# A change to a kernel

A Trainium2 kernel in raw Bass. Each change is traced through the code before it is run; then its result is given, and at the end why.

## The inputs

From the reference program:

~~~python
kernel_name = 'mk_conv_preact_d2_conv_nchw256_r2_2fc7af'
~~~

The reference program's inputs, by name, type and shape:

~~~text
x: float32 [4, 128, 48, 48]
L0_conv_w_offset: float32 [27, 128, 3, 3]
L0_conv_b_offset: float32 [27]
L0_conv_w_conv: float32 [128, 128, 3, 3]
L0_conv_b_conv: float32 [128]
L0_conv_gamma: float32 [128]
L0_conv_beta: float32 [128]
L1_conv_weight: float32 [128, 128, 3, 3]
L1_conv_bias: float32 [128]
~~~

## The kernel

This version passes the check below. Parts that the changes do not touch are left out, as marked.

~~~python
import concourse.bass as bass
from concourse import mybir
from contextlib import ExitStack
F32 = mybir.dt.float32
I32 = mybir.dt.int32
ALU = mybir.AluOpType
ACT = mybir.ActivationFunctionType
P = 128
B, H, W = 4, 48, 48
HW = H * W
TAPS = 9
PW = W + 2
TILES = 3
CP = TILES * P
ROWS = CP // W
CHUNKS = HW // CP
ALL = B * CHUNKS
GROUP = 4
EPS = 1e-5
SIDE = H + 1
TABLE = SIDE * SIDE
ROUND = 12582912.0
NEWTON = 3
RSTEPS = 4 + 2 * NEWTON
LERPS = 3 * TILES
STEPS = 16
SHORT_STEPS = 13
BY_TILE = (ALL - 1,)
LERP = 3
def items(c):
    if c in BY_TILE:
        return [(k, (t,)) for t in range(TILES) for k in range(TAPS)]
    return [(k, tuple(range(TILES))) for k in range(TAPS)]
def first_item(c):
    return sum(len(items(i)) for i in range(c))
def tiles_before(c, i):
    return c * TAPS * TILES + sum(len(tiles) for _, tiles in items(c)[:i])
def last_use(c, k, tiles):
    return max(i for i, (tap, ts) in enumerate(items(c)) if tap == k and set(ts) & set(tiles))
def part_count(c):
    return c + (2 if 0 in BY_TILE else 1)
def pos_step(part):
    return (0, SHORT_STEPS)[part] + 1 if 0 in BY_TILE and part < 2 else (SHORT_STEPS if 0 in BY_TILE else 0) + (part - (0 in BY_TILE)) * STEPS + 1
def landed(c, i):
    k, tiles = items(c)[i]
    return 16 * (c * TILES + max(tiles) + 1)
BANDS = 4
BR = H // BANDS
BP = BR * W
HB = BP // 2
HALF = W // 2
XN_PARTS = 2
BAND_ORDER = (1, 0, 3, 2)
MIX = 4
def build(nc, x_d, tab_d, woff_d, wconv_d, w1_d, boff_d, par_d, grid_d, out_d):
    with ExitStack() as ctx:
        def sb(name, shape, dt=F32):
            return ctx.enter_context(nc.sbuf_tensor(name, shape, dt))
        def ps(name):
            return ctx.enter_context(nc.psum_tensor(name, [P, 512], F32))
        def sem(name):
            return ctx.enter_context(nc.semaphore(name))
# ... lines 63 to 77 left out
        params = sb("params", [P, 4])
# ... lines 79 to 82 left out
        mask = sb("mask", [P, TILES, 9])
# ... lines 84 to 99 left out
        dev = sb("dev", [P, 2])
        gscale = sb("gscale", [P, 2 * B])
        gshift = sb("gshift", [P, 2 * B, 17])
        ost = sb("ost", [P, ALL + 1, 6])
        last_stats = sb("last_stats", [P, 9])
        omv = sb("omv", [P, 2])
        wz = sb("wz", [P, TILES, 9])
        rq = sb("rq", [P, 4])
        eps = sb("eps", [P, 1])
        std = sb("std", [P, 2 * B + 1])
        bna = sb("bna", [P, 4])
        OMT = ps("OMT")
        VU = ps("VU")
        TP = (ps("TP0"), ps("TP1"))
        CO = (ps("CO0"), ps("CO1"))
        PA = (ps("PA0"), ps("PA1"))
        OM, OT, ST = OMT[0:27, 0:CP], OMT[:, CP:CP + 96], OMT[:, 500:502]
        VT, UT = VU[0:9, 0:CP], VU[0:9, CP:CP + P]
        MX = ((OMT, VU, *TP), (*CO, *PA))
        x0a_in, x0b_in = sem("x0a_in"), sem("x0b_in")
        xr_in = [sem(f"x{b}_in") for b in range(1, B)]
        wo_in = sem("wo_in")
        gr_in = sem("gr_in")
        wc_in = sem("wc_in")
        w1_in = sem("w1_in")
        consts = sem("consts")
# ... lines 126 to 130 left out
        xn_ready = sem("xn_ready")
# ... lines 132 to 137 left out
        mask_ready = sem("mask_ready")
        idx_ready = sem("idx_ready")
        wt_ready = sem("wt_ready")
# ... lines 141 to 148 left out
        conved = sem("conved")
        out_copied = sem("out_copied")
        index_step = sem("index_step")
        rsqrt_step = sem("rsqrt_step")
        bn_terms = sem("bn_terms")
        warm = sem("warm")
        std_ready = sem("std_ready")
        inv_ready = sem("inv_ready")
        bn_ready = sem("bn_ready")
        w_mixed = sem("w_mixed")
        relued = sem("relued")
# ... lines 160 to 168 left out
        block = ctx.enter_context(nc.Block())
        def interior(t, row, rows):
            return t[:, row:row + rows, 1:1 + W]
        def scale_of(n):
            return gscale[:, n:n + 1]
        def shift_of(n):
            return gshift[:, n, 8:9]
        def rows_of(t, start, n):
            return t[:, start:start + n].rearrange("p (r w) -> p r w", w=W)
        def co_bank(c, t):
            return CO[(c + t) % 2] if c == ALL - 1 else CO[c % 2]
        def add_band(eng, b, j):
            s = b * HW + j * BP
            return eng.tensor_tensor(x[:, s:s + BP], x[:, s:s + BP], o[:, s:s + BP], ALU.add)
        def mix(eng, b, h, m):
            first, rows = (0, BR + 2) if h == 0 else (h * BR + 2, BR)
            src = xn[:, b * PW + first:b * PW + first + rows, :]
            d0, d2 = src[:, :, 0:W:2], src[:, :, 2:PW:2]
            d1, d3 = src[:, :, 1:W:2], src[:, :, 3:PW:2]
            p, q, op = ((d0, d2, ALU.subtract), (d1, d2, ALU.add), (d2, d1, ALU.subtract), (d1, d3, ALU.subtract))[m]
            return eng.tensor_tensor(mixed[:, m, first:first + rows, :], p, q, op)
        @block.sync
        def _(sp):
            sp.dma_start(x[:, 0:HW // 2], x_d[:, 0, 0:HW // 2]).then_inc(x0a_in, 16)
            sp.dma_start(x[:, HW // 2:HW], x_d[:, 0, HW // 2:]).then_inc(x0b_in, 16)
            sp.dma_start(woff[:], woff_d).then_inc(wo_in, 16)
            sp.dma_start(boff[:], boff_d).then_inc(wo_in, 16)
            sp.dma_start(grid[:], grid_d).then_inc(gr_in, 16)
            sp.dma_start(wconv[:], wconv_d).then_inc(wc_in, 16)
            sp.dma_start(params[:], par_d).then_inc(wc_in, 16)
            for b in range(1, B):
                if b > 1:
                    sp.wait_ge(xr_in[b - 2], 16)
                sp.dma_start(x[:, b * HW:(b + 1) * HW], x_d[:, b]).then_inc(xr_in[b - 1], 16)
            sp.dma_start(w1[:], w1_d).then_inc(w1_in, 16)
            for n in range(B * BANDS):
                sp.wait_ge(finished, 2 * n + 2)
                sp.dma_start(out_d[:, n * BP:(n + 1) * BP], x[:, n * BP:(n + 1) * BP]).then_inc(stored, 16)
            sp.wait_ge(stored, 16 * B * BANDS)
        @block.gpsimd
        def _(pl):
            xn4 = xn[:].rearrange("p (b r) w -> p b r w", b=B)
            pl.memset(wz[:], 0.0).then_inc(consts, 1)
            pl.memset(eps[:], EPS).then_inc(consts, 1)
            pl.memset(last_stats[:, 0:1], float(B * HW - P)).then_inc(consts, 1)
            pl.memset(gshift[:], 0.0).then_inc(consts, 1)
            pl.memset(gavg[:], 1.0 / GROUP).then_inc(consts, 1)
            pl.memset(ident[:], 0.0).then_inc(consts, 1)
            gv = gavg[:].rearrange("p (a b) -> p a b", b=GROUP)
            pl.wait_ge(consts, 5)
            pl.affine_select(out=gv, in_=gv, compare_op=ALU.is_ge, fill=0.0, base=0,
                             pattern=[[-GROUP, P // GROUP], [0, GROUP]], channel_multiplier=1).then_inc(consts, 1)
            pl.wait_ge(consts, 7)
            pl.affine_select(out=gv, in_=gv, compare_op=ALU.is_ge, fill=0.0, base=GROUP - 1,
                             pattern=[[GROUP, P // GROUP], [0, GROUP]], channel_multiplier=-1).then_inc(consts, 1)
            pl.affine_select(out=ident[:], in_=ident[:], compare_op=ALU.not_equal, fill=1.0, base=0,
                             pattern=[[-1, P]], channel_multiplier=1).then_inc(consts, 1)
            pl.memset(xn4[:, :, 0:PW:PW - 1, :], 0.0).then_inc(consts, 1)
            pl.memset(xn4[:, :, 1:1 + H, 0:PW:PW - 1], 0.0).then_inc(consts, 1)
            for c in range(ALL):
                pl.wait_ge(idx_ready, 1 if c == 0 else part_count(c))
                for i, (k, tiles) in enumerate(items(c)):
                    if c in BY_TILE and tiles[0]:
                        if c == 0 and tiles[0] == 1 and k == 0:
                            pl.wait_ge(idx_ready, 2)
                        pl.wait_ge(lerped, tiles_before(c, i - TAPS + 1) * LERP)
                    elif c:
                        pl.wait_ge(lerped, tiles_before(c - 1, last_use(c - 1, k, tiles) + 1) * LERP)
                    for t in tiles:
                        pl.indirect_dma_start(
                            out=g[:, k, t].rearrange("p q c -> p (q c)"), out_offset=None, in_=tab_d,
                            in_offset=bass.IndirectOffsetOnAxis(ap=idx[:, c % 2, t, k:k + 1], axis=0),
                        ).then_inc(gathered[k], 16)
            def add(b):
                for j in range(0, BANDS, 2):
                    pl.wait_ge(relued, b * BANDS + (BAND_ORDER.index(j) + 1))
                    add_band(pl, b, j).then_inc(added, 1)
            def mix_band(b, h):
                pl.wait_ge(normed, b * BANDS + (h + 1))
                if b:
                    pl.wait_ge(conv1, MIX * ((b - 1) * BANDS + min(h + 2, BANDS)))
                for m in range(MIX):
                    mix(pl, b, h, m).then_inc(mixed_ready, 1)
            add(0)
            for b in range(B - 1):
                mix_band(b, 1)
                mix_band(b, 2)
                add(b + 1)
                mix_band(b, 3)
                mix_band(b + 1, 0)
            for h in range(1, BANDS):
                mix_band(B - 1, h)
        @block.tensor
        def _(pe):
            def group_mean(n):
                pe.wait_ge(group_terms, 2 * n + 1)
                nc.tensor.matmul(ST[:, 0:1], gavg[:], mv[:, 0:1], start=True, stop=True).then_inc(group_sums, 1)
            def group_var(n):
                pe.wait_ge(group_terms, 2 * n + 2)
                nc.tensor.matmul(ST[:, 1:2], gavg[:], dev[:, 1:2], start=True, stop=True).then_inc(group_sums, 1)
            def shift_sums(b):
                pe.wait_ge(gn_ready, b + 1)
                for k in range(TAPS):
                    last = nc.tensor.matmul(UT, gshift[:, b, 8 - k:17 - k], wconv[:, k, :], start=(k == 0), stop=(k == TAPS - 1))
                last.then_inc(u_summed, 1)
            def warm_up(n):
                for _ in range(n):
                    nc.tensor.matmul(PA[0][:, 0:P], gavg[:], gavg[:], start=True, stop=True)
            def offset_conv(c, taps=range(TAPS), first=0, rows=ROWS):
                row = c // CHUNKS * PW + c % CHUNKS * ROWS + first
                for k in taps:
                    last = nc.tensor.matmul(OM[:, first * W:(first + rows) * W], woff[:, k, :],
                                            xn[:, row + k // 3:row + k // 3 + rows, k % 3:k % 3 + W],
                                            start=(k == 0), stop=(k == TAPS - 1))
                if taps[-1] == TAPS - 1:
                    last.then_inc(om_ready, 1)
            def turn_offsets(part, tiles=range(TILES)):
                pe.wait_ge(om_copied, part + 1)
                for t in tiles:
                    last = nc.tensor.transpose(OT[:, 32 * t:32 * t + 27], om[:, t * P:(t + 1) * P], ident[0:27, 0:27])
                last.then_inc(om_turned, 1)
            def turn_v(c):
                pe.wait_ge(v_ready, c + 1)
                for t in range(TILES):
                    last = nc.tensor.transpose(VT[:, t * P:(t + 1) * P], vsum[:, t, :], ident[:])
                last.then_inc(v_turned, 1)
            def conv_shift(c, t, lo, hi):
                if c + t > 1:
                    pe.wait_ge(out_copied, c + t - 1)
                pe.wait_ge(u_copied, c // CHUNKS + 1)
                pe.wait_ge(v_copied, c + 1)
                nc.tensor.matmul(co_bank(c, t)[:, lo:hi], ut[:, c // CHUNKS % 2, :], vt[:, lo:hi], start=True, stop=False)
            def conv_tap(c, i):
                k, tiles = items(c)[i]
                s = first_item(c) + i
                lo, hi = tiles[0] * P, (tiles[-1] + 1) * P
                if c == ALL - 1 and k == 0:
                    conv_shift(c, tiles[0], lo, hi)
                elif i == 0:
                    conv_shift(c, 0, 0, CP)
                    pe.wait_ge(wcs_ready, c // CHUNKS + 1)
                pe.wait_ge(copied, s + 1)
                nc.tensor.matmul(co_bank(c, tiles[0])[:, lo:hi], wcs[:, c // CHUNKS % 2, k, :], cols[:, s % 2, lo:hi],
                                 start=False, stop=(k == TAPS - 1)).then_inc(conved, 1)
            def turn_tap(c, i):
                k, tiles = items(c)[i]
# ... lines 315 to 318 left out
                for t in tiles:
                    last = nc.tensor.transpose(TP[s % 2][:, t * P:(t + 1) * P], acc[:, s % 3, t, :], ident[:])
                last.then_inc(turned, 1)
            pe.wait_ge(consts, 8)
            group_mean(0)
            group_var(0)
            pe.wait_ge(wo_in, 32)
            pe.wait_ge(xn_ready, 1)
            offset_conv(0)
            pe.wait_ge(consts, 9)
            turn_offsets(0)
            pe.wait_ge(wc_in, 32)
            shift_sums(0)
            pe.wait_ge(u_copied, 1)
            turn_v(0)
            for c in range(ALL):
                b, j = c // CHUNKS + 1, c % CHUNKS
                ahead = c + 1 < ALL
                prep = b < B
                at = (0, 1, 2, 3, 4, 6, 7)
                for k in range(len(items(c))):
                    if ahead and k in at[0:3]:
                        if k == at[0] and c == 0:
                            pe.wait_ge(xn_ready, XN_PARTS)
                        if k == at[0] and j == CHUNKS - 1:
                            pe.wait_ge(xn_ready, 2 * b + XN_PARTS)
                        if k == at[0]:
                            pe.wait_ge(wt_ready, part_count(c))
                        third = at.index(k)
                        offset_conv(c + 1, range(3 * third, 3 * third + 3))
# ... lines 349 to 359 left out
                    if prep and (j, k) == (1, 7):
                        pe.wait_ge(wt_ready, part_count(c + 1))
                        group_mean(b)
                    if prep and (j, k) == (2, 7):
                        pe.wait_ge(wt_ready, part_count(c + 1))
                        group_var(b)
                    if prep and (j, k) == (4, 2):
                        pe.wait_ge(v_copied, c + 1)
                        shift_sums(b)
            conv_tap(ALL - 1, len(items(ALL - 1)) - 1)
            warm_up(12)
            pe.wait_ge(relued, 1)
            warm_up(10)
            def layer1_band(n, h, stats=None):
                if n > 1:
                    pe.wait_ge(finished, 2 * (n - 1))
                for m in range(MIX):
# ... lines 377 to 380 left out
                    for ky in range(3):
                        w = (w1_rows[:, ky, 0], w_plus[:, ky], w_minus[:, ky], w1_rows[:, ky, 2])[m]
                        r = h * BR + ky
                        last = nc.tensor.matmul(MX[h % 2][m][:, 0:HB], w, mixed[:, m, r:r + BR, :], start=(ky == 0), stop=(ky == 2))
                    last.then_inc(conv1, 1)
                    if stats is not None and m == 0:
                        group_mean(stats)
# ... lines 388 to 395 left out
        @block.scalar
        def _(act):
            def norm_xn(b, part):
                first, last = ((0, ROWS + 1), (ROWS + 1, H))[part]
                act.wait_ge(gn_ready, b + 1)
                nc.scalar.activation(interior(xn, b * PW + 1 + first, last - first), rows_of(x, b * HW + first * W, (last - first) * W),
                                     ACT.Identity, scale=scale_of(b), bias=shift_of(b)).then_inc(xn_ready, 1)
            def scale_weights(b):
                act.wait_ge(gn_ready, b + 1)
                act.wait_ge(wc_in, 32)
                if b > 1:
                    act.wait_ge(conved, first_item((b - 1) * CHUNKS))
                nc.scalar.activation(wcs[:, b % 2].rearrange("p k c -> p (k c)"), wconv[:].rearrange("p k c -> p (k c)"),
                                     ACT.Copy, scale=scale_of(b)).then_inc(wcs_ready, 1)
            def copy_u(b):
                act.wait_ge(u_summed, b + 1)
                nc.scalar.activation(ut[:, b % 2, :], UT, ACT.Copy).then_inc(u_copied, 1)
            def copy_offsets(part, lo=0, hi=CP):
                act.wait_ge(om_ready, part + 1)
                nc.scalar.activation(om[:, lo:hi], OM[:, lo:hi], ACT.Identity, bias=boff[:]).then_inc(om_copied, 1)
            def masks(part, lo=0, hi=TILES):
                act.wait_ge(om_turned, part + 1)
                act.wait_ge(index_step, pos_step(part))
                nc.scalar.activation(mask[:, lo:hi], OT.rearrange("p (t n) -> p t n", n=32)[:, lo:hi, 18:27], ACT.Sigmoid).then_inc(mask_ready, 1)
            def deviation_of(n):
                act.wait_ge(group_sums, 2 * n + 2)
                nc.scalar.activation(std[:, n:n + 1], ST[:, 1:2], ACT.Sqrt, bias=eps[:]).then_inc(std_ready, 1)
            def copy_v(c):
                act.wait_ge(v_turned, c + 1)
                if c:
                    act.wait_ge(conved, first_item(c - 1) + 1)
                nc.scalar.activation(vt[:], VT, ACT.Copy).then_inc(v_copied, 1)
            def copy_cols(c, i):
                k, tiles = items(c)[i]
                s = first_item(c) + i
                act.wait_ge(turned, s + 1)
                if s > 1:
                    act.wait_ge(conved, s - 1)
                lo, hi = tiles[0] * P, (tiles[-1] + 1) * P
                nc.scalar.activation(cols[:, s % 2, lo:hi], TP[s % 2][:, lo:hi], ACT.Copy).then_inc(copied, 1)
            def copy_out_tile(t):
                lo, hi = t * P, (t + 1) * P
                act.wait_ge(conved, first_item(ALL - 1) + (t + 1) * TAPS)
                nc.scalar.activation(o[:, (ALL - 1) * CP + lo:(ALL - 1) * CP + hi], co_bank(ALL - 1, t)[:, lo:hi],
                                     ACT.Identity, bias=params[:, 0:1]).then_inc(out_copied, 1)
            def copy_out(c):
                act.wait_ge(conved, first_item(c + 1))
                nc.scalar.activation(o[:, c * CP:(c + 1) * CP], CO[c % 2][:, 0:CP], ACT.Identity, bias=params[:, 0:1]).then_inc(out_copied, 1)
            def scale_tap(c, i):
                k, tiles = items(c)[i]
                s = first_item(c) + i
                act.wait_ge(gathered[k], landed(c, i))
                if s > 1:
                    act.wait_ge(lerped, (tiles_before(c, i - 1) if i else tiles_before(c - 1, len(items(c - 1)) - 1)) * LERP)
                for t in tiles:
                    nc.scalar.activation(PA[s % 2][:, t * P:(t + 1) * P], g[:, k, t, 0, :], ACT.Copy,
                                         scale=wt[:, c % 2, 0, t, k:k + 1]).then_inc(scaled, 1)
            act.wait_ge(consts, 2)
            nc.scalar.activation(mask[:], wz[:], ACT.Sigmoid).then_inc(warm, 1)
            act.wait_ge(x0b_in, 16)
            act.wait_ge(consts, 11)
            norm_xn(0, 0)
            norm_xn(0, 1)
            act.wait_ge(wo_in, 32)
            copy_offsets(0)
            masks(0)
            scale_weights(0)
            copy_u(0)
            copy_v(0)
            for c in range(ALL):
                b, j = c // CHUNKS + 1, c % CHUNKS
                ahead = c + 1 < ALL
                prep = b < B
                at = (0, 1, 2, 3, 4, 6, 7)
                act.wait_ge(wt_ready, part_count(c))
                for k in range(len(items(c))):
                    scale_tap(c, k)
                    if k:
                        copy_cols(c, k - 1)
                    elif c:
                        copy_cols(c - 1, len(items(c - 1)) - 1)
                    if c and k == 1:
                        copy_out(c - 1)
                    if c == ALL - 1 and k == 3:
                        nc.scalar.activation(rq[:, 0:1], eps[:], ACT.Sqrt, bias=eps[:]).then_inc(warm, 1)
                    if c == ALL - 1 and k % TAPS == 1 and k > 1:
                        copy_out_tile(k // TAPS - 1)
                    if ahead and k == at[3]:
                        copy_offsets(part_count(c + 1) - 1)
                    if ahead and k == at[4]:
# ... lines 486 to 493 left out
                    if prep and (j, k) == (4, 5):
                        copy_u(b)
            copy_cols(ALL - 1, len(items(ALL - 1)) - 1)
            copy_out_tile(TILES - 1)
            def relu(b):
                for j in BAND_ORDER:
                    ob = o[:, b * HW + j * BP:b * HW + (j + 1) * BP]
                    nc.scalar.activation(ob, ob, ACT.Relu, scale=bna[:, 0:1], bias=bna[:, 1:2]).then_inc(relued, 1)
            def normalise(b):
                act.wait_ge(gn_ready, b + B + 1)
                for h in range(BANDS):
                    first, last = (h * BR + 1 if h else 0), min((h + 1) * BR + 1, H)
                    nc.scalar.activation(interior(xn, b * PW + first + 1, last - first), rows_of(x, b * HW + first * W, (last - first) * W),
                                         ACT.Identity, scale=scale_of(b + B), bias=shift_of(b + B)).then_inc(normed, 1)
            act.wait_ge(bn_terms, ALL + 6)
            nc.scalar.activation(std[:, 2 * B:], omv[:, 1:2], ACT.Sqrt, bias=eps[:]).then_inc(std_ready, 1)
            act.wait_ge(bn_ready, 2)
            for b in range(B):
                relu(b)
                deviation_of(b + B)
                normalise(b)
        @block.vector
        def _(dve):
            def rsqrt(n, out, var):
                done = [0]
                def step(ins):
                    done[0] += 1
                    ins.then_inc(rsqrt_step, 1)
                    dve.wait_ge(rsqrt_step, n * RSTEPS + done[0])
                v, y, t, nv = (rq[:, i:i + 1] for i in range(4))
                nc.vector.tensor_scalar(nv, var, EPS, -0.5, ALU.add, ALU.mult).then_inc(rsqrt_step, 1)
                done[0] += 1
                step(nc.vector.tensor_scalar(v, var, EPS, None, ALU.add))
                step(nc.vector.tensor_scalar(t.bitcast(I32), v.bitcast(I32), 1, None, ALU.arith_shift_right))
                step(nc.vector.tensor_scalar(y.bitcast(I32), t.bitcast(I32), -1.0, float(0x5F3759DF), ALU.mult, ALU.add))
                for i in range(NEWTON):
                    step(nc.vector.tensor_scalar(t, y, y, nv, ALU.mult, ALU.mult))
                    step(nc.vector.scalar_tensor_tensor(out if i == NEWTON - 1 else y, t, 1.5, y, ALU.add, ALU.mult))
            stats_done = [0]
            def aggregate(slots):
                dve.wait_ge(stats_in, stats_done[0])
                nc.vector.bn_aggr(mv[:], bst[:, 0:slots].rearrange("p a b -> p (a b)")).then_inc(group_terms, 1)
            def deviation(n):
                dve.wait_ge(group_sums, 2 * n + 1)
                dve.wait_ge(group_terms, 2 * n + 1)
                nc.vector.tensor_tensor(dev[:, 0:1], mv[:, 0:1], ST[:, 0:1], ALU.subtract).then_inc(dev_ready, 1)
                dve.wait_ge(dev_ready, n + 1)
                nc.vector.scalar_tensor_tensor(dev[:, 1:2], dev[:, 0:1], dev[:, 0:1], mv[:, 1:2], ALU.mult, ALU.add).then_inc(group_terms, 1)
            stds = [0]
            def inverse_std(n, out):
                stds[0] += 1
                dve.wait_ge(std_ready, stds[0])
                nc.vector.reciprocal(out, std[:, n:n + 1]).then_inc(inv_ready, 1)
                dve.wait_ge(inv_ready, stds[0])
            def group_scale_std(n):
                inverse_std(n, scale_of(n))
                nc.vector.scalar_tensor_tensor(shift_of(n), ST[:, 0:1], -1.0, scale_of(n), ALU.mult, ALU.mult).then_inc(gn_ready, 1)
            def group_scale(n, nr):
                dve.wait_ge(group_sums, 2 * n + 2)
                rsqrt(nr, scale_of(n), ST[:, 1:2])
                nc.vector.scalar_tensor_tensor(shift_of(n), ST[:, 0:1], -1.0, scale_of(n), ALU.mult, ALU.mult).then_inc(gn_ready, 1)
            def statistics(b):
                for j in range(CHUNKS):
                    if b == 0 and j == CHUNKS // 2:
                        dve.wait_ge(x0b_in, 16)
                    nc.vector.bn_stats(bst[:, j, :], x[:, b * HW + j * CP:b * HW + (j + 1) * CP]).then_inc(stats_in, 1)
                stats_done[0] += CHUNKS
                aggregate(CHUNKS)
            steps = [0]
            def indices(c, part, lo=0, hi=TILES):
                def step(ins):
                    steps[0] += 1
                    ins.then_inc(index_step, 1)
                    dve.wait_ge(index_step, steps[0])
                assert steps[0] + 1 == pos_step(part)
                b, j = divmod(c, CHUNKS)
                ot = OT.rearrange("p (t n) -> p t n", n=32)
                n = slice(lo, hi)
                dve.wait_ge(om_turned, part + 1)
                step(nc.vector.tensor_tensor(pos[:, n], ot[:, n, 0:18], grid[:, j, n], ALU.add))
                step(nc.vector.tensor_scalar(pos[:, n], pos[:, n], -1.0, float(H), ALU.max, ALU.min))
                step(nc.vector.tensor_scalar(low[:, n], pos[:, n], -0.5, ROUND, ALU.add, ALU.add))
                step(nc.vector.tensor_scalar(low[:, n], low[:, n], -ROUND, -1.0, ALU.add, ALU.max))
                step(nc.vector.tensor_scalar(low[:, n], low[:, n], float(H - 1), None, ALU.min))
                step(nc.vector.scalar_tensor_tensor(idxf[:, n], low[:, n, 0:9], float(SIDE), low[:, n, 9:18], ALU.mult, ALU.add))
                nc.vector.tensor_scalar(idx[:, c % 2, n], idxf[:, n], float(b * TABLE + SIDE + 1), None, ALU.add).then_inc(idx_ready, 1)
                step(nc.vector.tensor_tensor(frac[:, n], pos[:, n], low[:, n], ALU.subtract))
                step(nc.vector.tensor_scalar(rest[:, n], frac[:, n], -1.0, 1.0, ALU.mult, ALU.add))
                dve.wait_ge(mask_ready, part + 1)
                nc.vector.tensor_tensor(my[:, 0, n], mask[:, n], rest[:, n, 0:9], ALU.mult).then_inc(index_step, 1)
                steps[0] += 1
                step(nc.vector.tensor_tensor(my[:, 1, n], mask[:, n], frac[:, n, 0:9], ALU.mult))
                for q in range(4):
                    last = nc.vector.tensor_tensor(wt[:, c % 2, q, n], my[:, q // 2, n], (frac if q % 2 else rest)[:, n, 9:18], ALU.mult)
                    if q < 3:
                        last.then_inc(index_step, 1)
                        steps[0] += 1
                last.then_inc(wt_ready, 1)
                if hi < TILES:
                    return
                step(nc.vector.tensor_scalar(edge[:], pos[:], -1.0, float(H), ALU.mult, ALU.add))
                step(nc.vector.scalar_tensor_tensor(inside[:], pos[:], 1.0, edge[:], ALU.add, ALU.min))
                step(nc.vector.scalar_tensor_tensor(vm[:], inside[:, :, 0:9], 1.0, mask[:], ALU.min, ALU.mult))
                if c:
                    dve.wait_ge(v_turned, c)
                nc.vector.scalar_tensor_tensor(vsum[:], inside[:, :, 9:18], 1.0, vm[:], ALU.min, ALU.mult).then_inc(v_ready, 1)
            def tile_statistics(t):
                dve.wait_ge(out_copied, ALL + t)
                out = last_stats[:, 3:9] if t == TILES - 1 else ost[:, ALL - 1 + t, :]
                lo = (ALL - 1) * CP + t * P
                nc.vector.bn_stats(out, o[:, lo:lo + P]).then_inc(bn_terms, 1)
            def out_statistics(c):
                dve.wait_ge(out_copied, c + 1)
                nc.vector.bn_stats(ost[:, c, :], o[:, c * CP:(c + 1) * CP]).then_inc(bn_terms, 1)
            def lerp_tap(c, i):
                k, tiles = items(c)[i]
                s = first_item(c) + i
                done = tiles_before(c, i)
                dve.wait_ge(gathered[k], landed(c, i))
                dve.wait_ge(scaled, done + len(tiles))
                for q in range(1, 4):
                    for n, t in enumerate(tiles):
                        if q > 1:
                            dve.wait_ge(lerped, done * LERP + (q - 2) * len(tiles) + n + 1)
                        if q == 3 and n == 0 and s > 2:
                            dve.wait_ge(turned, s - 2)
                        a = PA[s % 2][:, t * P:(t + 1) * P]
                        nc.vector.scalar_tensor_tensor(acc[:, s % 3, t, :] if q == 3 else a, g[:, k, t, q, :],
                                                       wt[:, c % 2, q, t, k:k + 1], a, ALU.mult, ALU.add).then_inc(lerped, 1)
            dve.wait_ge(x0a_in, 16)
            statistics(0)
            deviation(0)
            group_scale(0, 0)
            dve.wait_ge(gr_in, 16)
            dve.wait_ge(warm, 1)
            indices(0, 0)
            for c in range(ALL):
                b, j = c // CHUNKS + 1, c % CHUNKS
                prep = b < B
                at = (0, 1, 2, 3, 4, 6, 7)
                for k in range(len(items(c))):
                    lerp_tap(c, k)
                    if c and k == 2:
                        out_statistics(c - 1)
                    if c == ALL - 1 and k % TAPS == 2 and k > 2:
                        tile_statistics(k // TAPS - 1)
                    if c == ALL - 1 and k == 2 * TAPS + 3:
                        dve.wait_ge(bn_terms, ALL + 1)
                        nc.vector.bn_aggr(omv[:], ost[:].rearrange("p a b -> p (a b)")).then_inc(bn_terms, 1)
                    if c == ALL - 1 and k == 2 * TAPS + 4:
                        dve.wait_ge(bn_terms, ALL + 2)
                        nc.vector.tensor_scalar(last_stats[:, 1:2], omv[:, 0:1], 1.0, None, ALU.mult).then_inc(bn_terms, 1)
                        nc.vector.tensor_scalar(last_stats[:, 2:3], omv[:, 1:2], float(B * HW - P), None, ALU.mult).then_inc(bn_terms, 1)
                    if c + 1 < ALL and k == at[4]:
                        indices(c + 1, part_count(c + 1) - 1)
                    if prep and (j, k) == (1, 5):
                        dve.wait_ge(xr_in[b - 1], 16)
                        statistics(b)
                    if prep and (j, k) == (2, 5):
                        deviation(b)
                    if prep and (j, k) == (3, 5):
                        group_scale(b, b)
                    if c == ALL - 2 and k == 6:
                        dve.wait_ge(w1_in, 16)
                        nc.vector.tensor_scalar(w_outer, w1_rows[:, :, 0], 0.5, None, ALU.mult).then_inc(w_mixed, 1)
                        dve.wait_ge(w_mixed, 1)
                        nc.vector.scalar_tensor_tensor(w_outer, w1_rows[:, :, 2], 0.5, w_outer, ALU.mult, ALU.add).then_inc(w_mixed, 1)
                        dve.wait_ge(w_mixed, 2)
                        nc.vector.scalar_tensor_tensor(w_plus, w1_rows[:, :, 1], 0.5, w_outer, ALU.mult, ALU.add).then_inc(w_mixed, 1)
                        nc.vector.scalar_tensor_tensor(w_minus, w1_rows[:, :, 1], -0.5, w_outer, ALU.mult, ALU.add).then_inc(w_mixed, 1)
            tile_statistics(TILES - 1)
            dve.wait_ge(bn_terms, ALL + 4 + 1)
            dve.wait_ge(wc_in, 32)
            nc.vector.bn_aggr(omv[:], last_stats[:]).then_inc(bn_terms, 1)
            inverse_std(2 * B, bna[:, 2:3])
            nc.vector.scalar_tensor_tensor(bna[:, 3:4], bna[:, 2:3], -1.0, params[:, 1:2], ALU.mult, ALU.mult).then_inc(bn_terms, 1)
            nc.vector.tensor_tensor(bna[:, 0:1], bna[:, 2:3], params[:, 1:2], ALU.mult).then_inc(bn_ready, 1)
            dve.wait_ge(bn_terms, ALL + 7)
            nc.vector.scalar_tensor_tensor(bna[:, 1:2], omv[:, 0:1], bna[:, 3:4], params[:, 2:3], ALU.mult, ALU.add).then_inc(bn_ready, 1)
            def sums(b):
                def pieces(j):
                    for i in range(2):
                        s = b * HW + j * BP + i * HB
                        nc.vector.bn_stats(bst[:, 2 * j + i, :], x[:, s:s + HB]).then_inc(stats_in, 1)
                for j in range(1, BANDS, 2):
                    dve.wait_ge(relued, b * BANDS + (BAND_ORDER.index(j) + 1))
                    add_band(nc.vector, b, j).then_inc(summed, 1)
                    dve.wait_ge(summed, b * (BANDS // 2) + (j // 2 + 1))
                    pieces(j)
                for j in range(0, BANDS, 2):
                    dve.wait_ge(added, b * (BANDS // 2) + (j // 2 + 1))
                    pieces(j)
                stats_done[0] += 2 * BANDS
                aggregate(2 * BANDS)
            def finish(n, h):
                pairs = x[:, n * BP:(n + 1) * BP].rearrange("p (i two) -> p i two", two=2)
                even, odd = pairs[:, :, 0], pairs[:, :, 1]
                m0, m1, m2, m3 = (t[:, 0:HB] for t in MX[h % 2])
                s = n * 4
                dve.wait_ge(conv1, MIX * n + 2)
                nc.vector.scalar_tensor_tensor(even, m1, params[:, 3:4], even, ALU.add, ALU.add).then_inc(unmixed, 1)
                nc.vector.scalar_tensor_tensor(odd, m1, params[:, 3:4], odd, ALU.add, ALU.add).then_inc(unmixed, 1)
                dve.wait_ge(unmixed, s + 1)
                nc.vector.tensor_tensor(even, even, m0, ALU.add).then_inc(unmixed, 1)
                dve.wait_ge(conv1, MIX * n + 3)
                dve.wait_ge(unmixed, s + 2)
                nc.vector.tensor_tensor(odd, odd, m2, ALU.subtract).then_inc(unmixed, 1)
                dve.wait_ge(unmixed, s + 3)
                nc.vector.tensor_tensor(even, even, m2, ALU.add).then_inc(finished, 1)
                dve.wait_ge(conv1, MIX * n + 4)
                dve.wait_ge(unmixed, s + 4)
                nc.vector.tensor_tensor(odd, odd, m3, ALU.subtract).then_inc(finished, 1)
            sums(0)
            deviation(B)
            group_scale_std(B)
            dve.wait_ge(normed, 1)
            for m in range(MIX):
                mix(nc.vector, 0, 0, m).then_inc(mixed0, 1)
            for b in range(B - 1):
                finish(b * BANDS, 0)
                sums(b + 1)
                finish(b * BANDS + 1, 1)
                deviation(b + B + 1)
                group_scale_std(b + B + 1)
                finish(b * BANDS + 2, 2)
                finish(b * BANDS + 3, 3)
            for h in range(BANDS):
                finish((B - 1) * BANDS + h, h)
def kernel(x, L0_conv_w_offset, L0_conv_b_offset, L0_conv_w_conv, L0_conv_b_conv, L0_conv_gamma, L0_conv_beta,
# ... lines 723 to 726 left out
    def taps_first(w):
        return np.ascontiguousarray(np.transpose(w, (1, 2, 3, 0))).reshape(P, TAPS, w.shape[0])
# ... lines 729 to 748 left out
    aps = [nc.dram_tensor(name, a.shape, F32, kind="ExternalInput").ap() for name, a in arrays.items()]
    out = nc.dram_tensor("out_dram", (P, B * HW), F32, kind="ExternalOutput").ap()
# ... lines 751 to 755 left out
~~~

## The check

Each version is built for the chip and then run in the instruction-level simulator with its race detector on. The run must end, and the outputs must be finite and agree with the reference within bounds. A version can fail by a data race, a semaphore race, a deadlock, NaN or inf, wrong values, a read of memory that it has not written, or a refusal by the build. The simulator fills memory that was never written with NaN and refuses most reads of bytes that still belong to an earlier tile. The race detector takes semaphore waits and drains, with what follows from them, as order. Queue order serves between TensorE's matmuls and transposes, except in the row-tile case below; on another engine it does not order a compute instruction's write after an earlier compute instruction's read, whatever the distance. It also counts as data races, when nothing orders them, two engines on one PSUM bank and 32-partition quadrant, reads included; two matmuls from different row tiles of one tiling mode into one bank and quadrant; and two Pool instructions in which different Q7 cores both read or both write the same 16 partitions, the cores being counted from each operand's start partition. A wait on an engine's compute instruction covers its earlier compute instructions. Most reads of SBUF or PSUM bytes last written under another tensor's name are refused, padding included.

## Change 1, to the kernel above

~~~diff
--- before.py
+++ after.py
@@ -25,7 +25,8 @@
 LERPS = 3 * TILES
 STEPS = 16
 SHORT_STEPS = 13
-BY_TILE = (ALL - 1,)
+TILE_ROWS = 3
+BY_TILE = (0,)
 LERP = 3
 def items(c):
     if c in BY_TILE:
@@ -49,7 +50,7 @@
 BP = BR * W
 HB = BP // 2
 HALF = W // 2
-XN_PARTS = 2
+XN_PARTS = 3
 BAND_ORDER = (1, 0, 3, 2)
 MIX = 4
 def build(nc, x_d, tab_d, woff_d, wconv_d, w1_d, boff_d, par_d, grid_d, out_d):
@@ -100,8 +101,7 @@
         dev = sb("dev", [P, 2])
         gscale = sb("gscale", [P, 2 * B])
         gshift = sb("gshift", [P, 2 * B, 17])
-        ost = sb("ost", [P, ALL + 1, 6])
-        last_stats = sb("last_stats", [P, 9])
+        ost = sb("ost", [P, ALL, 6])
         omv = sb("omv", [P, 2])
         wz = sb("wz", [P, TILES, 9])
         rq = sb("rq", [P, 4])
@@ -116,7 +116,7 @@
         OM, OT, ST = OMT[0:27, 0:CP], OMT[:, CP:CP + 96], OMT[:, 500:502]
         VT, UT = VU[0:9, 0:CP], VU[0:9, CP:CP + P]
         MX = ((OMT, VU, *TP), (*CO, *PA))
-        x0a_in, x0b_in = sem("x0a_in"), sem("x0b_in")
+        x0a_in, x0b_in, x0c_in = sem("x0a_in"), sem("x0b_in"), sem("x0c_in")
         xr_in = [sem(f"x{b}_in") for b in range(1, B)]
         wo_in = sem("wo_in")
         gr_in = sem("gr_in")
@@ -176,7 +176,7 @@
         def rows_of(t, start, n):
             return t[:, start:start + n].rearrange("p (r w) -> p r w", w=W)
         def co_bank(c, t):
-            return CO[(c + t) % 2] if c == ALL - 1 else CO[c % 2]
+            return CO[(c + t) % 2] if c == ALL - 1 and c in BY_TILE else CO[c % 2]
         def add_band(eng, b, j):
             s = b * HW + j * BP
             return eng.tensor_tensor(x[:, s:s + BP], x[:, s:s + BP], o[:, s:s + BP], ALU.add)
@@ -189,8 +189,8 @@
             return eng.tensor_tensor(mixed[:, m, first:first + rows, :], p, q, op)
         @block.sync
         def _(sp):
-            sp.dma_start(x[:, 0:HW // 2], x_d[:, 0, 0:HW // 2]).then_inc(x0a_in, 16)
-            sp.dma_start(x[:, HW // 2:HW], x_d[:, 0, HW // 2:]).then_inc(x0b_in, 16)
+            sp.dma_start(x[:, 0:HW // 3], x_d[:, 0, 0:HW // 3]).then_inc(x0a_in, 16)
+            sp.dma_start(x[:, 2 * HW // 3:HW], x_d[:, 0, 2 * HW // 3:]).then_inc(x0c_in, 16)
             sp.dma_start(woff[:], woff_d).then_inc(wo_in, 16)
             sp.dma_start(boff[:], boff_d).then_inc(wo_in, 16)
             sp.dma_start(grid[:], grid_d).then_inc(gr_in, 16)
@@ -210,15 +210,14 @@
             xn4 = xn[:].rearrange("p (b r) w -> p b r w", b=B)
             pl.memset(wz[:], 0.0).then_inc(consts, 1)
             pl.memset(eps[:], EPS).then_inc(consts, 1)
-            pl.memset(last_stats[:, 0:1], float(B * HW - P)).then_inc(consts, 1)
             pl.memset(gshift[:], 0.0).then_inc(consts, 1)
             pl.memset(gavg[:], 1.0 / GROUP).then_inc(consts, 1)
             pl.memset(ident[:], 0.0).then_inc(consts, 1)
             gv = gavg[:].rearrange("p (a b) -> p a b", b=GROUP)
-            pl.wait_ge(consts, 5)
+            pl.wait_ge(consts, 4)
             pl.affine_select(out=gv, in_=gv, compare_op=ALU.is_ge, fill=0.0, base=0,
                              pattern=[[-GROUP, P // GROUP], [0, GROUP]], channel_multiplier=1).then_inc(consts, 1)
-            pl.wait_ge(consts, 7)
+            pl.wait_ge(consts, 6)
             pl.affine_select(out=gv, in_=gv, compare_op=ALU.is_ge, fill=0.0, base=GROUP - 1,
                              pattern=[[GROUP, P // GROUP], [0, GROUP]], channel_multiplier=-1).then_inc(consts, 1)
             pl.affine_select(out=ident[:], in_=ident[:], compare_op=ALU.not_equal, fill=1.0, base=0,
@@ -293,8 +292,10 @@
                     last = nc.tensor.transpose(VT[:, t * P:(t + 1) * P], vsum[:, t, :], ident[:])
                 last.then_inc(v_turned, 1)
             def conv_shift(c, t, lo, hi):
-                if c + t > 1:
+                if c == ALL - 1:
                     pe.wait_ge(out_copied, c + t - 1)
+                elif c > 1:
+                    pe.wait_ge(out_copied, c - 1)
                 pe.wait_ge(u_copied, c // CHUNKS + 1)
                 pe.wait_ge(v_copied, c + 1)
                 nc.tensor.matmul(co_bank(c, t)[:, lo:hi], ut[:, c // CHUNKS % 2, :], vt[:, lo:hi], start=True, stop=False)
@@ -302,10 +303,9 @@
                 k, tiles = items(c)[i]
                 s = first_item(c) + i
                 lo, hi = tiles[0] * P, (tiles[-1] + 1) * P
-                if c == ALL - 1 and k == 0:
+                if k == 0:
                     conv_shift(c, tiles[0], lo, hi)
-                elif i == 0:
-                    conv_shift(c, 0, 0, CP)
+                if i == 0:
                     pe.wait_ge(wcs_ready, c // CHUNKS + 1)
                 pe.wait_ge(copied, s + 1)
                 nc.tensor.matmul(co_bank(c, tiles[0])[:, lo:hi], wcs[:, c // CHUNKS % 2, k, :], cols[:, s % 2, lo:hi],
@@ -319,14 +319,19 @@
                 for t in tiles:
                     last = nc.tensor.transpose(TP[s % 2][:, t * P:(t + 1) * P], acc[:, s % 3, t, :], ident[:])
                 last.then_inc(turned, 1)
-            pe.wait_ge(consts, 8)
+            pe.wait_ge(consts, 7)
+            warm_up(11)
             group_mean(0)
             group_var(0)
             pe.wait_ge(wo_in, 32)
             pe.wait_ge(xn_ready, 1)
-            offset_conv(0)
-            pe.wait_ge(consts, 9)
-            turn_offsets(0)
+            offset_conv(0, first=0, rows=TILE_ROWS)
+            pe.wait_ge(consts, 8)
+            turn_offsets(0, (0,))
+            pe.wait_ge(mask_ready, 1)
+            pe.wait_ge(xn_ready, 2)
+            offset_conv(0, first=TILE_ROWS, rows=ROWS - TILE_ROWS)
+            turn_offsets(1, (1, 2))
             pe.wait_ge(wc_in, 32)
             shift_sums(0)
             pe.wait_ge(u_copied, 1)
@@ -335,7 +340,7 @@
                 b, j = c // CHUNKS + 1, c % CHUNKS
                 ahead = c + 1 < ALL
                 prep = b < B
-                at = (0, 1, 2, 3, 4, 6, 7)
+                at = (9, 10, 11, 12, 13, 16, 17) if c == 0 else (0, 1, 2, 3, 4, 6, 7)
                 for k in range(len(items(c))):
                     if ahead and k in at[0:3]:
                         if k == at[0] and c == 0:
@@ -367,9 +372,6 @@
                         pe.wait_ge(v_copied, c + 1)
                         shift_sums(b)
             conv_tap(ALL - 1, len(items(ALL - 1)) - 1)
-            warm_up(12)
-            pe.wait_ge(relued, 1)
-            warm_up(10)
             def layer1_band(n, h, stats=None):
                 if n > 1:
                     pe.wait_ge(finished, 2 * (n - 1))
@@ -396,7 +398,7 @@
         @block.scalar
         def _(act):
             def norm_xn(b, part):
-                first, last = ((0, ROWS + 1), (ROWS + 1, H))[part]
+                first, last = (((0, TILE_ROWS + 1), (TILE_ROWS + 1, ROWS + 1), (ROWS + 1, H)) if b == 0 else ((0, ROWS + 1), (ROWS + 1, H)))[part]
                 act.wait_ge(gn_ready, b + 1)
                 nc.scalar.activation(interior(xn, b * PW + 1 + first, last - first), rows_of(x, b * HW + first * W, (last - first) * W),
                                      ACT.Identity, scale=scale_of(b), bias=shift_of(b)).then_inc(xn_ready, 1)
@@ -433,11 +435,6 @@
                     act.wait_ge(conved, s - 1)
                 lo, hi = tiles[0] * P, (tiles[-1] + 1) * P
                 nc.scalar.activation(cols[:, s % 2, lo:hi], TP[s % 2][:, lo:hi], ACT.Copy).then_inc(copied, 1)
-            def copy_out_tile(t):
-                lo, hi = t * P, (t + 1) * P
-                act.wait_ge(conved, first_item(ALL - 1) + (t + 1) * TAPS)
-                nc.scalar.activation(o[:, (ALL - 1) * CP + lo:(ALL - 1) * CP + hi], co_bank(ALL - 1, t)[:, lo:hi],
-                                     ACT.Identity, bias=params[:, 0:1]).then_inc(out_copied, 1)
             def copy_out(c):
                 act.wait_ge(conved, first_item(c + 1))
                 nc.scalar.activation(o[:, c * CP:(c + 1) * CP], CO[c % 2][:, 0:CP], ACT.Identity, bias=params[:, 0:1]).then_inc(out_copied, 1)
@@ -450,25 +447,34 @@
                 for t in tiles:
                     nc.scalar.activation(PA[s % 2][:, t * P:(t + 1) * P], g[:, k, t, 0, :], ACT.Copy,
                                          scale=wt[:, c % 2, 0, t, k:k + 1]).then_inc(scaled, 1)
+            act.dma_start(x[:, HW // 3:2 * HW // 3], x_d[:, 0, HW // 3:2 * HW // 3]).then_inc(x0b_in, 16)
             act.wait_ge(consts, 2)
-            nc.scalar.activation(mask[:], wz[:], ACT.Sigmoid).then_inc(warm, 1)
-            act.wait_ge(x0b_in, 16)
-            act.wait_ge(consts, 11)
+            nc.scalar.activation(mask[:, 0, 0:1], wz[:, 0, 0:1], ACT.Sqrt, bias=eps[:])
+            deviation_of(0)
+            act.wait_ge(consts, 10)
             norm_xn(0, 0)
+            nc.scalar.activation(mask[:, 2], wz[:, 2], ACT.Sigmoid).then_inc(warm, 1)
+            act.wait_ge(wo_in, 32)
+            copy_offsets(0, 0, TILE_ROWS * W)
             norm_xn(0, 1)
-            act.wait_ge(wo_in, 32)
-            copy_offsets(0)
-            masks(0)
+            masks(0, 0, 1)
+            norm_xn(0, 2)
+            act.wait_ge(wt_ready, 1)
+            copy_offsets(1, TILE_ROWS * W, CP)
+            scale_tap(0, 0)
+            scale_tap(0, 1)
+            masks(1, 1, TILES)
             scale_weights(0)
             copy_u(0)
             copy_v(0)
+            copy_cols(0, 0)
             for c in range(ALL):
                 b, j = c // CHUNKS + 1, c % CHUNKS
                 ahead = c + 1 < ALL
                 prep = b < B
-                at = (0, 1, 2, 3, 4, 6, 7)
+                at = (9, 10, 11, 12, 13, 16, 17) if c == 0 else (0, 1, 2, 3, 4, 6, 7)
                 act.wait_ge(wt_ready, part_count(c))
-                for k in range(len(items(c))):
+                for k in range(2 if c == 0 else 0, len(items(c))):
                     scale_tap(c, k)
                     if k:
                         copy_cols(c, k - 1)
@@ -476,10 +482,6 @@
                         copy_cols(c - 1, len(items(c - 1)) - 1)
                     if c and k == 1:
                         copy_out(c - 1)
-                    if c == ALL - 1 and k == 3:
-                        nc.scalar.activation(rq[:, 0:1], eps[:], ACT.Sqrt, bias=eps[:]).then_inc(warm, 1)
-                    if c == ALL - 1 and k % TAPS == 1 and k > 1:
-                        copy_out_tile(k // TAPS - 1)
                     if ahead and k == at[3]:
                         copy_offsets(part_count(c + 1) - 1)
                     if ahead and k == at[4]:
@@ -494,7 +496,7 @@
                     if prep and (j, k) == (4, 5):
                         copy_u(b)
             copy_cols(ALL - 1, len(items(ALL - 1)) - 1)
-            copy_out_tile(TILES - 1)
+            copy_out(ALL - 1)
             def relu(b):
                 for j in BAND_ORDER:
                     ob = o[:, b * HW + j * BP:b * HW + (j + 1) * BP]
@@ -505,12 +507,9 @@
                     first, last = (h * BR + 1 if h else 0), min((h + 1) * BR + 1, H)
                     nc.scalar.activation(interior(xn, b * PW + first + 1, last - first), rows_of(x, b * HW + first * W, (last - first) * W),
                                          ACT.Identity, scale=scale_of(b + B), bias=shift_of(b + B)).then_inc(normed, 1)
-            act.wait_ge(bn_terms, ALL + 6)
-            nc.scalar.activation(std[:, 2 * B:], omv[:, 1:2], ACT.Sqrt, bias=eps[:]).then_inc(std_ready, 1)
-            act.wait_ge(bn_ready, 2)
+            act.wait_ge(bn_ready, 1)
             for b in range(B):
                 relu(b)
-                deviation_of(b + B)
                 normalise(b)
         @block.vector
         def _(dve):
@@ -554,8 +553,10 @@
                 nc.vector.scalar_tensor_tensor(shift_of(n), ST[:, 0:1], -1.0, scale_of(n), ALU.mult, ALU.mult).then_inc(gn_ready, 1)
             def statistics(b):
                 for j in range(CHUNKS):
-                    if b == 0 and j == CHUNKS // 2:
+                    if b == 0 and j == CHUNKS // 3:
                         dve.wait_ge(x0b_in, 16)
+                    if b == 0 and j == 2 * CHUNKS // 3:
+                        dve.wait_ge(x0c_in, 16)
                     nc.vector.bn_stats(bst[:, j, :], x[:, b * HW + j * CP:b * HW + (j + 1) * CP]).then_inc(stats_in, 1)
                 stats_done[0] += CHUNKS
                 aggregate(CHUNKS)
@@ -597,11 +598,6 @@
                 if c:
                     dve.wait_ge(v_turned, c)
                 nc.vector.scalar_tensor_tensor(vsum[:], inside[:, :, 9:18], 1.0, vm[:], ALU.min, ALU.mult).then_inc(v_ready, 1)
-            def tile_statistics(t):
-                dve.wait_ge(out_copied, ALL + t)
-                out = last_stats[:, 3:9] if t == TILES - 1 else ost[:, ALL - 1 + t, :]
-                lo = (ALL - 1) * CP + t * P
-                nc.vector.bn_stats(out, o[:, lo:lo + P]).then_inc(bn_terms, 1)
             def out_statistics(c):
                 dve.wait_ge(out_copied, c + 1)
                 nc.vector.bn_stats(ost[:, c, :], o[:, c * CP:(c + 1) * CP]).then_inc(bn_terms, 1)
@@ -623,27 +619,20 @@
             dve.wait_ge(x0a_in, 16)
             statistics(0)
             deviation(0)
-            group_scale(0, 0)
+            group_scale_std(0)
             dve.wait_ge(gr_in, 16)
             dve.wait_ge(warm, 1)
-            indices(0, 0)
+            indices(0, 0, 0, 1)
             for c in range(ALL):
                 b, j = c // CHUNKS + 1, c % CHUNKS
                 prep = b < B
-                at = (0, 1, 2, 3, 4, 6, 7)
+                at = (9, 10, 11, 12, 13, 16, 17) if c == 0 else (0, 1, 2, 3, 4, 6, 7)
                 for k in range(len(items(c))):
                     lerp_tap(c, k)
+                    if c == 0 and k == 1:
+                        indices(0, 1, 1, TILES)
                     if c and k == 2:
                         out_statistics(c - 1)
-                    if c == ALL - 1 and k % TAPS == 2 and k > 2:
-                        tile_statistics(k // TAPS - 1)
-                    if c == ALL - 1 and k == 2 * TAPS + 3:
-                        dve.wait_ge(bn_terms, ALL + 1)
-                        nc.vector.bn_aggr(omv[:], ost[:].rearrange("p a b -> p (a b)")).then_inc(bn_terms, 1)
-                    if c == ALL - 1 and k == 2 * TAPS + 4:
-                        dve.wait_ge(bn_terms, ALL + 2)
-                        nc.vector.tensor_scalar(last_stats[:, 1:2], omv[:, 0:1], 1.0, None, ALU.mult).then_inc(bn_terms, 1)
-                        nc.vector.tensor_scalar(last_stats[:, 2:3], omv[:, 1:2], float(B * HW - P), None, ALU.mult).then_inc(bn_terms, 1)
                     if c + 1 < ALL and k == at[4]:
                         indices(c + 1, part_count(c + 1) - 1)
                     if prep and (j, k) == (1, 5):
@@ -652,7 +641,7 @@
                     if prep and (j, k) == (2, 5):
                         deviation(b)
                     if prep and (j, k) == (3, 5):
-                        group_scale(b, b)
+                        group_scale(b, b - 1)
                     if c == ALL - 2 and k == 6:
                         dve.wait_ge(w1_in, 16)
                         nc.vector.tensor_scalar(w_outer, w1_rows[:, :, 0], 0.5, None, ALU.mult).then_inc(w_mixed, 1)
@@ -661,15 +650,17 @@
                         dve.wait_ge(w_mixed, 2)
                         nc.vector.scalar_tensor_tensor(w_plus, w1_rows[:, :, 1], 0.5, w_outer, ALU.mult, ALU.add).then_inc(w_mixed, 1)
                         nc.vector.scalar_tensor_tensor(w_minus, w1_rows[:, :, 1], -0.5, w_outer, ALU.mult, ALU.add).then_inc(w_mixed, 1)
-            tile_statistics(TILES - 1)
-            dve.wait_ge(bn_terms, ALL + 4 + 1)
+            out_statistics(ALL - 1)
+            dve.wait_ge(bn_terms, ALL)
             dve.wait_ge(wc_in, 32)
-            nc.vector.bn_aggr(omv[:], last_stats[:]).then_inc(bn_terms, 1)
-            inverse_std(2 * B, bna[:, 2:3])
-            nc.vector.scalar_tensor_tensor(bna[:, 3:4], bna[:, 2:3], -1.0, params[:, 1:2], ALU.mult, ALU.mult).then_inc(bn_terms, 1)
-            nc.vector.tensor_tensor(bna[:, 0:1], bna[:, 2:3], params[:, 1:2], ALU.mult).then_inc(bn_ready, 1)
-            dve.wait_ge(bn_terms, ALL + 7)
-            nc.vector.scalar_tensor_tensor(bna[:, 1:2], omv[:, 0:1], bna[:, 3:4], params[:, 2:3], ALU.mult, ALU.add).then_inc(bn_ready, 1)
+            nc.vector.bn_aggr(omv[:], ost[:].rearrange("p a b -> p (a b)")).then_inc(bn_terms, 1)
+            dve.wait_ge(bn_terms, ALL + 1)
+            rsqrt(B - 1, bna[:, 2:3], omv[:, 1:2])
+            nc.vector.tensor_tensor(bna[:, 0:1], bna[:, 2:3], params[:, 1:2], ALU.mult).then_inc(bn_terms, 1)
+            dve.wait_ge(bn_terms, ALL + 2)
+            nc.vector.tensor_tensor(bna[:, 2:3], omv[:, 0:1], bna[:, 0:1], ALU.mult).then_inc(bn_terms, 1)
+            dve.wait_ge(bn_terms, ALL + 3)
+            nc.vector.tensor_tensor(bna[:, 1:2], params[:, 2:3], bna[:, 2:3], ALU.subtract).then_inc(bn_ready, 1)
             def sums(b):
                 def pieces(j):
                     for i in range(2):
@@ -705,7 +696,7 @@
                 nc.vector.tensor_tensor(odd, odd, m3, ALU.subtract).then_inc(finished, 1)
             sums(0)
             deviation(B)
-            group_scale_std(B)
+            group_scale(B, B)
             dve.wait_ge(normed, 1)
             for m in range(MIX):
                 mix(nc.vector, 0, 0, m).then_inc(mixed0, 1)
@@ -714,7 +705,7 @@
                 sums(b + 1)
                 finish(b * BANDS + 1, 1)
                 deviation(b + B + 1)
-                group_scale_std(b + B + 1)
+                group_scale(b + B + 1, b + B + 1)
                 finish(b * BANDS + 2, 2)
                 finish(b * BANDS + 3, 3)
             for h in range(BANDS):
~~~

### Trace

1. The hunks in order.
 - Constants: `BY_TILE = (0,)`, `TILE_ROWS = 3`, `XN_PARTS = 3`. These alter items, part counts and step counts.
 - `ost` shrinks to ALL slots and `last_stats` goes. `x0c_in` is new. `co_bank` gets a condition.
 - The x loads for b=0 become three, with the middle one on ACT. `consts` counts drop by one.
 - `conv_shift`/`conv_tap` (CO, `vt`, `out_copied`): the shift is now issued at every `k == 0`.
 - PE start-up: `warm_up(11)`, then the offset conv in two parts (OMT, `om`). Warm-ups at the end go.
 - `norm_xn` has three parts. `copy_out_tile` goes. The ACT prologue does Sqrt/Sigmoid on `mask` and two early `scale_tap` calls, and its loop for c=0 starts at k=2.
 - The BN tail is on `rsqrt`. `deviation_of(b + B)` goes, and the rsqrt numbering moves.
 - DVE: `indices` in two parts, and `at` is (9..13,16,17) for c=0.

2. Constants: HW=2304, CP=384, ROWS=8, CHUNKS=6, ALL=24. Chunk 0 has 27 items, so `first_item(1)`=27 and `first_item(24)`=234. A short `indices` makes 6 steps to idxf, 2 for frac/rest, 2 for my and 3 for wt: 13 = SHORT_STEPS. `pos_step` gives 1, 14, 30; the full part adds 16, to 29. The assert holds.

3. `consts`: wz 1, eps 2, gshift 3, gavg 4, ident 5, selects 6, 7, 8, borders 9, 10. Pool waits 4 and 6, PE 7 and 8, ACT 2 and 10. Each covers the bytes it needs.

4. Does the split offset conv read unwritten xn? Rows 0..2 need padded rows 0..4, interior 0..3; `norm_xn(0, 0)` writes rows 0..3. The second part reads interior to row 8, and part 1 writes 4..8. Part 0 fills om columns 0..143, enough for tile 0, and part 1 fills 144..383. Closed by `pe.wait_ge(xn_ready, 2)`.

5. OMT collisions: DVE reads OT in its first step, `masks` waits `index_step` 1, and PE writes the second part only after `mask_ready` 1. The second round is the same with 14 and `wt_ready` 2. ST: ACT's Sqrt follows `group_sums` 2, DVE reads it after `std_ready`, and PE writes next after `xn_ready` 1, which follows `gn_ready`. These are closed.

6. Is the unsignalled Sqrt write to `mask` ordered? `deviation_of` comes after it on ACT, `std_ready` reaches DVE, and `gn_ready` returns, so later mask writes are ordered. `mask[:, 2]` signals `warm`, which DVE waits for before `index_step`. `wz` and `eps` come under consts 2. The operands are ordinary SBUF reads and writes for ScalarE.

7. Prologue cycle? ACT waits `wt_ready` 1, which needs only part 0. The two `scale_tap` calls need gathers from `idx_ready` 1. DVE then does lerps 0 and 1 and `indices(0, 1, 1, TILES)`, which needs `om_turned` 2; PE gives it before `shift_sums`. `copy_v(0)` gets `v_ready` from part 1. No cycle shows in the printed lines. `turn_tap` is partly left out.

8. `gathered[k]`: could tile 1's increments meet the wait for 16? Item 9 is issued after `lerped` 3, item 10 after 6, so tile 0's transfer was consumed first. The Trainium skill's warning on two DMAs sharing a semaphore is met by that wait.

9. PSUM in CO[0]: the tile-1 shift has start=True and clears the bank's written bits, but tile 0's nine taps are over by then. The skill's PSUM page says bits, not data, are cleared, so tile 0's sums stay. `copy_out(0)` waits conved 27. At c=23, t=0 the wait is `out_copied` 22, which covers chunk 21 in CO[1].

10. Is `vt` still chunk 0's when the later shifts read it? `copy_v(c)` waits `conved, first_item(c - 1) + 1`; for c=1 that is conved 1. This was right when one shift at item 0 read all of `vt`. Now `if k == 0: conv_shift(c, tiles[0], lo, hi)` reads `vt[:, 0:128]` at item 0, `vt[:, 128:256]` at item 9 and `vt[:, 256:384]` at item 18. `vt` has one buffer, and `pe.wait_ge(v_copied, c + 1)` at c=0 asks only for 1, met since the prologue.

11. When does `copy_v(1)` run? Its call is in the left-out ACT lines. The printed uses of `at` are 0..4; entries 5 and 6 remain, 16 and 17 for c=0, and the two V operations still without a printed place in the loop are `turn_v` and `copy_v`. That points to `copy_v(1)` at ACT k=17, after `copy_cols(0, 16)`. `v_turned` 2 needs `indices(1, 2)` at DVE k=13, which is ahead of item 18, so nothing holds it back.

12. Would that be a race or an ordered overwrite? The lagging `conv_tap(0, 17)` waits copied 18. That copy is issued at ACT k=18, after `copy_v(1)`, and a wait on it covers the earlier instruction. PE's tile-2 shift follows in queue order. So it reads chunk 1's V in place of chunk 0's: ordered, finite, wrong for 128 positions of image 0. Item 9 precedes `turn_v(1)` on PE, so tile 1 is sound.

13. How large is it? The term is V times U, with U from `gshift`, the negative group mean times scale. With near-zero group means U is small, and chunk 0 tile 2 differs from chunk 1 tile 2 only in masks and border factors. The error is perhaps a few thousandths after BN; the bound is not given. It could pass a loose bound.

14. rsqrt numbering: groups 1..3 take 0..2, BN takes B-1=3, then 4, 5, 6, 7. Ten steps each, no gap. `std_ready` is used once, with `stds` 1.

15. BN tail: 24 statistics bring `bn_terms` to 24, aggregate 25, scale 26, product 27, then `bn_ready` 1. The reuse of `bna[:, 2:3]` follows the wait for 26. `ost` has 24 equal-count slots, all written.

16. Removed waits: `pe.wait_ge(relued, 1)` went with the warm-ups. Layer 1 needs mixed inputs, which follow `normed`, `gn_ready` and the last output copies; `layer1_band`'s own waits are partly left out. ST's last DVE read still precedes `gn_ready`.

17. x loads: thirds of 768 columns are two chunks each; `statistics(0)` waits `x0b_in` at j=2 and `x0c_in` at j=4. Every normalise follows `gn_ready`. Closed.

18. Weighing: synchronisation, counts and banks hold in the printed lines. The fault is `vt` overwritten before chunk 0's third tile reads it, since `copy_v`'s guard counts one shift while three now read. It is ordered, so the likely result is wrong values; a pass remains possible if the error sits inside the bound.

Verdict before the run: it gives wrong values (chance of passing: 41 in 100).

### Result

The version passed the check.

## Why change 1 passed

A near version deadlocked:

~~~text
DeadlockException: Deadlock detected!
simulate(): machine quiescent with 76 timeline(s) still parked — deadlock:
  core 0 I-12082: parked on SemWait { wait: SyncWait { sync_type: semaphore, id: 145, ant_name: Some("rsqrt_step"), wait_mode: sem_ge_imm, wait_value: Some(42), wait_reg: None }, receive_overhead_ns: 7 }
  core 0 I-2309: parked on SemWait { wait: SyncWait { sync_type: semaphore, id: 152, ant_name: Some("relued"), wait_mode: sem_ge_imm, wait_value: Some(2), wait_reg: None }, receive_overhead_ns: 35 }
[cut]
~~~

From that version to this one:

~~~diff
--- before.py
+++ after.py
@@ -656,5 +656,5 @@
             nc.vector.bn_aggr(omv[:], ost[:].rearrange("p a b -> p (a b)")).then_inc(bn_terms, 1)
             dve.wait_ge(bn_terms, ALL + 1)
-            rsqrt(B, bna[:, 2:3], omv[:, 1:2])
+            rsqrt(B - 1, bna[:, 2:3], omv[:, 1:2])
             nc.vector.tensor_tensor(bna[:, 0:1], bna[:, 2:3], params[:, 1:2], ALU.mult).then_inc(bn_terms, 1)
             dve.wait_ge(bn_terms, ALL + 2)
@@ -697,5 +697,5 @@
             sums(0)
             deviation(B)
-            group_scale(B, B + 1)
+            group_scale(B, B)
             dve.wait_ge(normed, 1)
             for m in range(MIX):
@@ -706,5 +706,5 @@
                 finish(b * BANDS + 1, 1)
                 deviation(b + B + 1)
-                group_scale(b + B + 1, b + B + 2)
+                group_scale(b + B + 1, b + B + 1)
                 finish(b * BANDS + 2, 2)
                 finish(b * BANDS + 3, 3)
~~~

`rsqrt` waits on an absolute count, `dve.wait_ge(rsqrt_step, n * RSTEPS + done[0])`, so `n` must equal the number of earlier `rsqrt` calls. RSTEPS is 10 and each call makes ten increments. The change moves group 0 to `group_scale_std(0)`, which makes none. Groups 1 to 3 use `group_scale(b, b - 1)`, thus 0, 1 and 2, and leave the count at 30. `rsqrt(B - 1, bna[:, 2:3], omv[:, 1:2])` then takes 3, and `group_scale(B, B)` with `group_scale(b + B + 1, b + B + 1)` takes 4 to 7. No gap remains.

The near version had `rsqrt(B, ...)`. Its first wait comes after two instructions and asks for 4*10+2 = 42, while the count can reach only 32. That is the message's `wait_value: Some(42)` on `rsqrt_step`. The parked `relued` wait for 2 is likely Pool's `add(0)`, since `BAND_ORDER.index(0) + 1` is 2. `bn_ready` never comes, so no `relu` runs.

The later calls were one too high as well: after correcting BN alone, `group_scale(B, B + 1)` would ask for 52 against 42 (not run). The rule comes from the code, and the message confirms it.

On a chip. No chip run of this version is shown, and a pass in the simulator leaves that open.

The trace in hindsight. Step 14 counted the numbering rightly and closed the real risk. The verdict went wrong, and steps 11, 12 and 18, on which it rests, depend on a line that is not printed: step 11 takes `copy_v(1)` to be "at ACT k=17" from the unused `at` entries, and step 18 turns that into "The fault is `vt` overwritten". The printed guard, `act.wait_ge(conved, first_item(c - 1) + 1)`, gives only a moment before which `copy_v(1)` may not run. It does not show where ACT issues it.

What the printed code does show is that `conv_shift` now reads `vt` at items 0, 9 and 18, and that its own `v_copied` wait does not ask for the old contents to stay. That is an open risk, not a shown overwrite.

Step 13 had already noted that the error could fit a loose bound, so even its own chain did not carry a verdict of failure. Whether the passing version reads chunk 1's V for tile 2 is not settled: either the copy comes late enough or the error lies within the bound (not run).

To carry over. When a change takes one call off a helper whose semaphore waits are computed from a call index, renumber every later call and compare each wait with the increments issued by then.
